# A change to a kernel

A Trainium2 kernel in raw Bass. Each change is traced through the code before it is run; then its result is given, and at the end why.

## The inputs

The reference program's inputs, by name, type and shape:

~~~text
x: float32 [64, 128, 384]
adj: float32 [64, 128, 128]
L0_gnn_Wq: float32 [384, 384]
L0_gnn_bq: float32 [384]
L0_gnn_Wk: float32 [384, 384]
L0_gnn_bk: float32 [384]
L0_gnn_Wv: float32 [384, 384]
L0_gnn_bv: float32 [384]
L0_gnn_beta: float32 []
L1_gnn_Wl: float32 [2, 384, 384]
L1_gnn_bl: float32 [2, 384]
L1_gnn_Ws: float32 [2, 384, 384]
L1_gnn_bs: float32 [2, 384]
L1_gnn_Wr: float32 [2, 384, 384]
L1_gnn_br: float32 [2, 384]
L1_gnn_ln_w: float32 [2, 384]
L1_gnn_ln_b: float32 [2, 384]
L2_gnn_Wq: float32 [384, 384]
L2_gnn_Wk: float32 [384, 384]
L2_gnn_Wv: float32 [384, 384]
L2_gnn_bv: float32 [384]
L2_gnn_Wo: float32 [384, 384]
L2_gnn_bo: float32 [384]
L3_gnn_W_left: float32 [384, 384]
L3_gnn_b_left: float32 [384]
L3_gnn_W_self: float32 [384, 384]
L3_gnn_b_self: float32 [384]
L3_gnn_W_right: float32 [384, 384]
L3_gnn_b_right: float32 [384]
L3_gnn_gamma: float32 [384]
L3_gnn_beta: float32 [384]
~~~

## The kernel

This version passes the check below. Parts that the changes do not touch are left out, as marked.

~~~python
import concourse.bass as bass
from concourse import mybir
from contextlib import ExitStack
FP32 = mybir.dt.float32
FP32R = mybir.dt.float32r
ALU = mybir.AluOpType
ACT = mybir.ActivationFunctionType
AX = mybir.AxisListType
def hold(eng, sem, value):
    if isinstance(value, int) and value <= 0:
        return
    eng.wait_ge(sem, value)
def build(nc: bass.Bass, t, out: bass.AP):
    GRAPHS, N, D = t["x"].shape
    PAIRS = GRAPHS // 2
# ... lines 16 to 30 left out
    PHASES = [
        dict(kind="attention", k=0, p=0, r=0, src=t["x"], res=t["x"], dst=h[0], masked=True,
# ... lines 33 to 41 left out
        dict(kind="attention", k=1, p=3, r=2, src=h[2], res=h[2], dst=h[3], masked=False,
# ... lines 43 to 54 left out
    with ctx:
# ... lines 56 to 159 left out
        y_stats_ready, y_mv_ready, y_var_ready, y_rstd_ready = sem("y_stats_ready"), sem("y_mv_ready"), sem("y_var_ready"), sem("y_rstd_ready")
        result_ready = sem("result_ready")
# ... lines 162 to 168 left out
        rcp_ready, scale_ready, prob_ready = sem("rcp_ready"), sem("scale_ready"), sem("prob_ready")
# ... lines 170 to 174 left out
        weighted_ready = sem("weighted_ready")
# ... lines 176 to 232 left out
        def rows_of(ph, j):
            if isinstance(j, int) and j >= PAIRS:
                return (PHASES[ph["p"] + 1], j - PAIRS) if ph["p"] + 1 < len(PHASES) else (None, None)
            return ph, j
# ... lines 237 to 242 left out
        def is_first(i):
            return isinstance(i, int) and i == 0
        @block.sync
        def _(sp):
# ... lines 247 to 264 left out
            def load_adj(ph, j, s):
                user, at = (ph, j - 2) if not isinstance(j, int) or j >= 2 or ph["p"] == 0 else (PHASES[ph["p"] - 1], j - 2 + PAIRS)
                if user["kind"] == "attention" and user["masked"]:
# ... lines 268 to 276 left out
            def store(ph, i, g):
                sp.wait_ge(result_ready, 2 * (i + PAIRS * ph["p"]) + g + 1)
# ... lines 279 to 290 left out
            for ph in PHASES:
                if ph["r"] is not None:
                    load_res(ph, 0, 0)
                def step(i, s):
                    nph, nj = rows_of(ph, i + 2)
                    if ph["kind"] == "attention":
                        if not is_last(i):
                            load_x(*rows_of(ph, i + 3), 1 - s)
                    elif nph:
                        load_x(nph, nj, s)
                    if is_first(i):
# ... lines 302 to 318 left out
        def _(pe):
# ... lines 320 to 327 left out
            def attention(ph):
                k, ws = ph["k"], ph["p"] % 2
                before = PHASES[ph["p"] - 1] if ph["p"] else None
# ... lines 331 to 362 left out
                def scores(I, s, g, first=False):
# ... lines 364 to 366 left out
                    elif first and before:
                        pe.wait_ge(self_ready, 2 * PAIRS * (before["k"] + 1))
# ... lines 369 to 380 left out
                def transpose_prob(I, g, groups):
                    n = 2 * I + g
                    for r in groups:
                        if ph["masked"]:
# ... lines 385 to 397 left out
                def weigh_values(I, R0, s, g, first=False):
                    n = 2 * I + g
                    if first and before:
                        pe.wait_ge(c_sum_ready, 2 * PAIRS * (before["k"] + 1))
                    if g == 0:
                        await_first_probT(I, 1)
                        await_first_probT(I, 3)
                    else:
                        pe.wait_ge(probT_ready, 6 * (I + 1))
                    pe.wait_ge(v_ready, n + 1)
                    hold(pe, res_used, R0 + g - 1)
                    for m in range(C):
                        for r in range(R):
                            e = m * 128 + r * HD
                            last = nc.tensor.matmul(PAIR_BANKS[g][r * HD:(r + 1) * HD, m * 128:(m + 1) * 128],
                                                    v[s][:, g, e:e + HD], prob[g][:, r, m, :], start=True, stop=True)
                    last.then_inc(att_in_psum, 1)
                def mix_heads(I, g):
                    n = 2 * I + g
                    pe.wait_ge(att_ready, n + 1)
                    if ph["masked"]:
                        for c in range(C):
                            last = nc.tensor.transpose(PAIR_BANKS[g][:, c * 128:(c + 1) * 128], attT[g][:, c, :], ident[:, :])
                    else:
                        pe.wait_ge(att_lo_ready, n + 1 - 2 * PAIRS * k)
                        att = {"hi": attT_hi[g], "lo": attT_lo[g]}
                        steps = [(a, b, c) for c in range(C) for a, b in (("hi", "hi"), ("hi", "lo"), ("lo", "hi"))]
                        for x, (a, b, c) in enumerate(steps):
                            last = nc.tensor.matmul(PAIR_BANKS[g][:, 0:D], att[a][:, c, :], w[b][:, 3, c, :],
                                                    start=x == 0, stop=x == len(steps) - 1)
                    last.then_inc(mixed_in_psum, 1)
                def step(i, s, main=True):
                    I, J, o = i + PAIRS * k, i + 1 + PAIRS * k, 1 - s
                    R0 = 2 * (i + PAIRS * ph["r"])
                    opening = not is_last(i)
                    start = isinstance(i, int) and i == -1
                    P0 = PAIRS * ph["p"]
                    if start and before:
                        pe.wait_ge(dT_ready, 2 * PAIRS * (before["k"] + 1))
                    q_free = [[(v_ready, 2 * J - 1)], [(v_ready, 2 * J)]]
                    whole, none, some = (0, 3 * C), (0, 0), 2 * C
                    def q_of_high():
                        pe.wait_ge(xT_hi_ready, i + 2 + P0)
                        opening_qk(o, 0, q_in_psum, q_free, start, ((0, some), none, none))
                    if opening and main and ph["masked"]:
# ... lines 443 to 453 stand in the diff
                        opening_qk(o, 0, q_in_psum, q_free, start, ((some, 3 * C), whole, whole))
                    if is_last(i):
                        pe.wait_ge(v_ready, 2 * PAIRS * (k + 1))
                        for g in range(2):
                            products_of_rows(PHASES[ph["p"] + 1], 0, g)
                    if main:
                        scores(I, s, 1)
                    if start:
                        await_weight(1)
                    if opening:
                        opening_qk(o, 1, k_in_psum, [[(q_ready, 2 * J + 1)], [(q_ready, 2 * J + 2)]])
                    if start:
                        await_weight(2)
                    if ph["masked"]:
                        if main:
                            transpose_prob(I, 0, range(R))
                        if opening:
# ... lines 471 to 479 stand in the diff
                        if opening:
                            opening_v(J, o, 0)
                        if main:
                            transpose_prob(I, 0, (2, 3))
                        if opening:
                            opening_v(J, o, 1)
                        if main:
                            weigh_values(I, R0, s, 0, is_first(i))
                            transpose_prob(I, 1, range(R))
                            if is_first(i):
                                await_weight(3)
# ... lines 491 to 498 stand in the diff
                w = {"hi": w_hi[ws], "lo": w_lo[ws]}
                ring = {("left", 0): 0, ("right", 0): 1, ("self", 0): 2, ("left", 1): 3, ("right", 1): 0, ("self", 1): 1}
                def project(i, I, s, g, first):
                    xT = {"hi": xT_hi[s], "lo": xT_lo[s]}
                    pe.wait_ge(xT_hi_ready, i + 1 + PAIRS * ph["p"])
                    pe.wait_ge(xT_lo_ready, i + 1 + PAIRS * ph["p"])
                    frees = {("left", 0): (sides_ready, 4 * I), ("right", 0): (self_ready, 2 * I),
                             ("self", 0): (self_ready, 2 * I - 1), ("left", 1): (sides_ready, 4 * I - 1),
                             ("right", 1): (sides_ready, 4 * I + 1), ("self", 1): (sides_ready, 4 * I + 2)}
                    for weight, which in enumerate(("left", "right", "self")):
                        hold(pe, *frees[which, g])
                        dst = RING_BANKS[ring[which, g]][:, 0:D]
                        if first:
                            pe.wait_ge(w_hi_ready, blocks_before(ph["p"]) + C * (weight + 1))
                            pe.wait_ge(w_lo_ready, blocks_before(ph["p"]) + C * (weight + 1))
                        steps = [(a, b, c) for c in range(C) for a, b in (("hi", "hi"), ("hi", "lo"), ("lo", "hi"))]
                        for x, (a, b, c) in enumerate(steps):
                            last = nc.tensor.matmul(dst, xT[a][:, c, g * N:(g + 1) * N], w[b][:, weight, c, :],
                                                    start=x == 0, stop=x == len(steps) - 1)
                        last.then_inc(proj_in_psum, 1)
                def transpose_delta(I, g):
                    n = 2 * I + g
                    pe.wait_ge(delta_ready, n + 1)
                    nc.tensor.transpose(U_BANKS[g][:, 0:N], delta[g][:, :], ident[:, :]).then_inc(dT_in_psum, 1)
                def context(I, g, first):
                    n = 2 * I + g
                    if first and before["kind"] == "attention":
                        pe.wait_ge(res_used, 2 * PAIRS * (before["r"] + 1) - 1 + g)
                    hold(pe, c_sum_ready, n - 1)
                    dst = CTX_BANKS[g][:, 0:D]
                    if g == 1:
# ... lines 530 to 543 left out
                def step(i, s):
                    I, o = i + PAIRS * k, 1 - s
                    if not (is_first(i) and before["kind"] == "attention"):
                        products_of_rows(ph, i, 0)
                        products_of_rows(ph, i, 1)
                    project(i, I, s, 0, is_first(i))
# ... lines 550 to 552 left out
                    context(I, 0, is_first(i))
                    context(I, 1, is_first(i))
# ... lines 555 to 559 left out
        def _(act):
# ... lines 561 to 577 left out
            def rows_high(ph, j, s):
                if ph is None:
                    return
                act.wait_ge(rows_transposed, j + 1 + PAIRS * ph["p"])
                user, at = previous_rows(ph, j, 2)
                if user and user["kind"] == "attention":
                    act.wait_ge(v_in_psum, 2 * (at + 1 + PAIRS * user["k"]))
                elif user:
                    act.wait_ge(proj_in_psum, 6 * (at + 1 + PAIRS * user["k"]))
                nc.scalar.activation(xT_hi[s][:, :, :], hT[:, :, :], ACT.Copy).then_inc(xT_hi_ready, 1)
# ... lines 588 to 597 left out
            def normalise_rows(ph, i, g):
                act.wait_ge(z_shift_ready, 2 * (i + PAIRS * (ph["k"] - 1)) + g + 1)
                hold(act, stored[g], 16 * (i + PAIRS * ph["p"]))
                nc.scalar.activation(y_out[g][:, :], y[g][:, :], ACT.Identity, bias=z_shift[g][:, 0:1],
                                     scale=z_rstd[g][:, 0:1]).then_inc(result_ready, 1)
# ... lines 603 to 607 left out
            def attention(ph):
                k, p = ph["k"], ph["p"]
                def opening_q(J, s, halves):
                    for half in halves:
# ... lines 612 to 615 left out
                        if ph["masked"]:
# ... lines 617 to 625 left out
                    act.wait_ge(k_in_psum, 2 * J + half + 1)
                    if half == 0:
                        hold(act, scores_in_psum, 2 * J - 2)
                    ms = ((0, 1), (2,))[half]
                    nc.scalar.activation(kT[s][:, ms[0]:ms[-1] + 1, :],
                                         PROJ_BANKS[half][:, 0:len(ms) * G2].rearrange("p (m q) -> p m q", q=G2),
                                         ACT.Copy).then_inc(k_ready, 1)
                def exps(I, g, groups):
                    n = 2 * I + g
                    for r in groups:
                        act.wait_ge(scores_ready, R * n + r + 1)
                        if r == 0:
                            hold(act, att_in_psum, n - 1)
                        for m in range(C):
                            hd = r * C + m
                            last = nc.scalar.activation(prob[g][:, r, m, :], score[g][:, r, m, :], ACT.Exp,
                                                        bias=neg_max[g][:, hd:hd + 1], scale=-1.0, accum_out=p_sum[g][:, hd:hd + 1])
                        last.then_inc(exp_ready, 1)
                def copy_probT(I, g):
                    n = 2 * I + g
                    for r in range(2 if g == 0 else R):
                        act.wait_ge(probT_in_psum, R * n + r + 1)
                        nc.scalar.activation(prob[g][:, r], SCORE_BANKS[r][:, 0:D].rearrange("p (m q) -> p m q", m=C),
                                             ACT.Copy).then_inc(probT_ready, 1)
                def copy_att(I, g):
                    n = 2 * I + g
                    act.wait_ge(att_in_psum, n + 1)
                    hold(act, mixed_in_psum, n - 1)
                    dst = attT[g] if ph["masked"] else attT_hi[g]
                    nc.scalar.activation(dst[:, :, :], PAIR_BANKS[g][:, 0:D].rearrange("p (c q) -> p c q", c=C),
                                         ACT.Copy).then_inc(att_ready, 1)
                def step(i, s, main=True):
# ... lines 658 to 665 stand in the diff
                        split_weights(0, range(C * len(ph["weights"])))
                        act.wait_ge(bq_ready, 1)
                    if main and ph["masked"]:
                        split_weights(p + 1, split_here(p + 1, i))
                    if main:
                        exps(I, 0, (0,))
                    if ph["masked"]:
                        if opening:
                            opening_q(J, o, (0,))
                        if main:
                            exps(I, 0, (1,))
                        if opening:
                            opening_q(J, o, (1,))
                        if main:
                            exps(I, 0, (2, 3))
                            exps(I, 1, (0, 1))
                    else:
                        if main:
                            exps(I, 0, (1, 2))
                        if opening:
                            opening_q(J, o, (0,))
                        if main:
                            exps(I, 0, (3,))
                        if opening:
                            opening_q(J, o, (1,))
                        if not main:
                            close_convolution(PHASES[p - 1])
                        if main:
                            exps(I, 1, (0,))
                        if opening:
                            opening_k(J, o, 0)
                        if main:
                            exps(I, 1, (1,))
                        if opening:
                            opening_k(J, o, 1)
                    if not main:
                        rows_high(ph, 1, 1)
# ... lines 703 to 719 stand in the diff
                def exp_u(I, g):
                    n = 2 * I + g
                    act.wait_ge(u_bias_ready, n + 1)
                    hold(act, delta_ready, n - 1)
                    hold(act, den_ready, n - 1)
                    nc.scalar.activation(u_exp[g][:, :], U_BANKS[g][:, 0:N], ACT.Exp, bias=u_bias[g][:, 0:1],
                                         scale=SCALE_GCN, accum_out=u_sum[g][:, 0:1]).then_inc(u_exp_ready, 1)
                def copy_self(I, g):
                    n = 2 * I + g
                    act.wait_ge(proj_in_psum, 3 * n + 3)
                    hold(act, c_sum_ready, n - 1)
                    nc.scalar.activation(h_self[g], RING_BANKS[2 - g][:, 0:D], ACT.Copy,
                                         scale=d_diag[g][:, 0:1]).then_inc(self_ready, 1)
                def side_high(I, x):
                    act.wait_ge(sides_ready, 4 * I + x + 1)
                    nc.scalar.activation(side_hi[:, x, :], (h_left[0], h_right[0])[x], ACT.Copy).then_inc(sides_hi_ready, 1)
                def delta_high(I):
                    act.wait_ge(dT_ready, 2 * I + 1)
                    nc.scalar.activation(dT_hi[:, :, :], dT[0][:, :, :], ACT.Copy).then_inc(dT_hi_ready, 1)
                def relu(cph, i, g):
                    act.wait_ge(c_out_ready, 2 * (i + PAIRS * cph["k"]) + g + 1)
                    hold(act, stored[g], 16 * (i + PAIRS * cph["p"]))
                    nc.scalar.activation(y_out[g][:, :], c_out[g], ACT.Relu).then_inc(result_ready, 1)
                def step(i, s, main=True):
                    I, J = i + PAIRS * k, i + 1 + PAIRS * k
                    cph, ci = closed_by(ph, i)
                    resid = cph and cph["r"] is not None
                    if main:
                        if cph:
                            square_context(cph, ci, 1)
                        exp_u(I, 0)
                        exp_u(I, 1)
                        rows_high(*rows_of(ph, i + 1), 1 - s)
# ... lines 753 to 768 left out
                    if main:
# ... lines 770 to 774 left out
            rows_high(PHASES[0], 0, 0)
# ... lines 776 to 778 left out
        def _(dve):
# ... lines 780 to 818 left out
            def transpose_rows(ph, j, s):
                if ph is None:
                    return
                J = j + PAIRS * ph["p"]
                dve.wait_ge(x_loaded[s], 4 * slot_count(J, s))
                hold(dve, xT_lo_ready, J)
                user, at = previous_rows(ph, j, 1)
                if user and user["kind"] == "gcn":
                    dve.wait_ge(u_in_psum, 2 * (at + 1 + PAIRS * user["k"]))
                nc.vector.transpose(hT[:, :, :].rearrange("p c q -> p (c q)"),
                                    x_in[s][:, :, :, :].rearrange("p c n e -> p (c n e)")).then_inc(rows_transposed, 1)
# ... lines 830 to 835 left out
            def row_stats(ph, i, g):
                dve.wait_ge(res_used, 2 * (i + PAIRS * ph["r"]) + g + 1)
                nc.vector.bn_stats(y_stats[g][:, :], y[g][:, :]).then_inc(y_stats_ready, 1)
            def row_mean(ph, i, g):
                n = 2 * (i + PAIRS * ph["k"]) + g
                dve.wait_ge(consts_set, CONSTS)
                dve.wait_ge(y_stats_ready, n + 1)
                nc.vector.bn_aggr(y_mv[g][:, :], y_stats[g][:, :]).then_inc(y_mv_ready, 1)
            def normalise(ph, i, g):
                n = 2 * (i + PAIRS * ph["k"]) + g
                dve.wait_ge(y_rstd_ready, n + 1)
                dve.wait_ge(y_mv_ready, n + 1)
                hold(dve, stored[g], 16 * (i + PAIRS * ph["p"]))
                nc.vector.tensor_scalar(y_out[g][:, :], y[g][:, :], y_mv[g][:, 0:1], y_rstd[g][:, 0:1],
                                        ALU.subtract, ALU.mult).then_inc(result_ready, 1)
            def attention(ph):
# ... lines 852 to 873 left out
                def take_scores(I, s, g, r):
                    n = 2 * I + g
                    if r == 0:
                        if ph["masked"]:
# ... lines 878 to 883 left out
                    added = s_add[s] if ph["masked"] else adj_in[s]
                    for m in range(C):
                        hd = r * C + m
                        last = nc.vector.tensor_tensor_reduce(
                            score[g][:, r, m, :], SCORE_BANKS[r][:, m * 128:(m + 1) * 128], added[:, g, :],
                            -1.0 if ph["masked"] else -2.0, LARGEST, ALU.add, ALU.min, neg_max[g][:, hd:hd + 1])
# ... lines 890 to 901 left out
                    dve.wait_ge(exp_ready, R * n + (half + 1) * R // 2)
                    if half == 0:
                        hold(dve, scale_ready, 3 * (i - 1) + 2 + g)
                    nc.vector.reciprocal(p_rcp[g][:, heads], p_sum[g][:, heads]).then_inc(rcp_ready, 1)
                def rcp_of_all(I, g):
                    n = 2 * I + g
                    dve.wait_ge(exp_ready, R * (n + 1))
                    nc.vector.reciprocal(p_rcp[g][:, :], p_sum[g][:, :]).then_inc(rcp_ready, 2)
                def scale_last_half(i):
                    g, H = 1, HEADS // 2
                    dve.wait_ge(gate_ready, 2 * i + 2)
                    dve.wait_ge(rcp_ready, 2 * (2 * (i + PAIRS * k) + 2))
                    nc.vector.tensor_tensor(p_scale[g][:, H:], p_gate[g][:, H:], p_rcp[g][:, H:], ALU.mult).then_inc(last_scale_ready, 1)
                    dve.wait_ge(last_scale_ready, i + 1)
                    heads = prob[g][:, :, :, :].rearrange("p r m q -> p (r m) q")[:, H:, :]
                    nc.vector.tensor_tensor(heads, heads, p_scale[g][:, H:].unsqueeze(2).to_broadcast([128, H, N]),
                                            ALU.mult).then_inc(last_prob_ready, 1)
                def copy_probT_rest(I):
                    for r in (2, 3):
                        dve.wait_ge(probT_in_psum, R * 2 * I + r + 1)
                        nc.vector.tensor_copy(prob[0][:, r], SCORE_BANKS[r][:, 0:D].rearrange("p (m q) -> p m q", m=C)
                                              ).then_inc(probT_rest_ready, 1)
                def att_low(I, g):
                    n = 2 * I + g
                    dve.wait_ge(att_ready, n + 1)
                    nc.vector.tensor_tensor(attT_lo[g][:, :, :],
                                            PAIR_BANKS[g][:, 0:D].rearrange("p (c q) -> p c q", c=C),
                                            attT_hi[g][:, :, :].bitcast(FP32), ALU.subtract).then_inc(att_lo_ready, 1)
                def residual(i, I, s, g):
                    n, R0 = 2 * I + g, i + PAIRS * ph["r"]
                    dve.wait_ge(mixed_in_psum, n + 1)
                    dve.wait_ge(res_loaded[s], slot_count(R0, s))
# ... lines 934 to 939 stand in the diff
                            ALU.mult).then_inc(weighted_ready, 1)
                        dve.wait_ge(weighted_ready, n + 1)
                        sums = y[g][:, :]
                    else:
                        dve.wait_ge(bo_added, i + 1)
                    nc.vector.tensor_tensor(y[g][:, :], sums, x_res[s][:, g, :], ALU.add).then_inc(res_used, 1)
                def step(i, s, main=True):
                    I, J, o = i + PAIRS * k, i + 1 + PAIRS * k, 1 - s
                    opening, closing, start = not is_last(i), main and not is_first(i), not main
                    if start:
                        if p > 0:
                            close_convolution(PHASES[p - 1])
                        if ph["masked"]:
                            split_weights(0, range(C * len(ph["weights"])))
                            dve.wait_ge(cols_loaded, 16 * 3)
                            nc.vector.tensor_scalar(bq_scaled[:, :], bq_col[:, :], SCALE_L0, None, ALU.mult).then_inc(bq_ready, 1)
                            opening_mask(0, J, o)
                            opening_k(J, o, 0)
                            opening_k(J, o, 1)
                        transpose_rows(ph, 1, 1)
                        if ph["masked"]:
# ... lines 961 to 982 stand in the diff
                        if opening:
                            opening_mask(i + 1, J, o)
                            opening_v(J, o, 1)
# ... lines 986 to 995 stand in the diff
                        take_scores(I, s, 0, 0)
                        take_scores(I, s, 0, 1)
                        if closing:
                            normalise(ph, i - 1, 0)
                        take_scores(I, s, 0, 2)
                        take_scores(I, s, 0, 3)
                        gate_rows(i, I, 0)
                        softmax_rcp(i, I, 0, 0)
                        prepare(p + 1, i, 1)
                        take_scores(I, s, 1, 0)
                        take_scores(I, s, 1, 1)
                        softmax_rcp(i, I, 0, 1)
                        take_scores(I, s, 1, 2)
                        take_scores(I, s, 1, 3)
                        if closing:
                            residual(i - 1, I - 1, o, 1)
                        gate_rows(i, I, 1)
                        softmax_rcp(i, I, 1, 0)
                        if opening:
                            opening_v(J, o, 0)
                        copy_probT_rest(I)
                        if closing:
                            row_stats(ph, i - 1, 1)
                        softmax_rcp(i, I, 1, 1)
                        scale_last_half(i)
                        att_low(I, 0)
                        if opening:
                            opening_v(J, o, 1)
                        if closing:
                            row_mean(ph, i - 1, 1)
                        if opening:
                            transpose_rows(*rows_of(ph, i + 2), s)
                        if closing:
                            normalise(ph, i - 1, 1)
                        residual(i, I, s, 0)
                        row_stats(ph, i, 0)
                        row_mean(ph, i, 0)
                step(-1, 1, main=False)
# ... lines 1034 to 1043 stand in the diff
                dve.wait_ge(ctx_in_psum, n + 1)
                dve.wait_ge(biased_ready, n + 1)
                nc.vector.tensor_tensor(c_sum[g], CTX_BANKS[g][:, 0:D], h_self[g], ALU.add).then_inc(c_sum_ready, 1)
            def apply_gain(ph, i, g):
                n = 2 * (i + PAIRS * ph["k"]) + g
                dve.wait_ge(c_sum_ready, n + 1)
                nc.vector.tensor_tensor(c_gain[g], c_sum[g], vec[ph["p"] % 2][:, GAIN, :], ALU.mult).then_inc(c_gain_ready, 1)
            def scale_and_shift(ph, i, g):
                n = 2 * (i + PAIRS * ph["k"]) + g
                dve.wait_ge(c_gain_ready, n + 1)
                dve.wait_ge(c_rs_step, 3 * (n + 1))
                if ph["r"] is None:
                    hold(dve, result_ready, 2 * (i - 1 + PAIRS * ph["p"]) + g + 1)
                nc.vector.scalar_tensor_tensor(c_out[g], c_gain[g], c_rs[g][:, 2:3], vec[ph["p"] % 2][:, SHIFT, :],
                                               ALU.mult, ALU.add).then_inc(c_out_ready, 1)
            def relu_and_residual(ph, i, s, g):
                if ph["r"] is None:
                    return
                dve.wait_ge(c_out_ready, 2 * (i + PAIRS * ph["k"]) + g + 1)
                dve.wait_ge(res_loaded[s], slot_count(i + PAIRS * ph["r"], s))
                dve.wait_ge(result_ready, 2 * (i - 1 + PAIRS * ph["p"]) + g + 1)
                nc.vector.scalar_tensor_tensor(y[g][:, :], c_out[g], 0.0, x_res[s][:, g, :],
                                               ALU.max, ALU.add, accum_out=z_sum[g][:, 0:1]).then_inc(res_used, 1)
            def row_negmean(ph, i, g):
                dve.wait_ge(res_used, 2 * (i + PAIRS * ph["r"]) + g + 1)
                nc.vector.tensor_scalar(z_bias[g][:, :], z_sum[g][:, :], -float(D) ** -1.5, None, ALU.mult)
                nc.vector.tensor_scalar(z_negmean[g][:, :], z_sum[g][:, :], -1.0 / D, None,
                                        ALU.mult).then_inc(z_negmean_ready, 1)
            def close_convolution(ph):
                i, s = PAIRS - 1, 1
                for g in range(2):
                    apply_gain(ph, i, g)
# ... lines 1076 to 1079 left out
            def convolution(ph):
# ... lines 1081 to 1145 left out
                def step(i, s, main=True):
                    I, J, o = i + PAIRS * k, i + 1 + PAIRS * k, 1 - s
                    if main:
# ... lines 1149 to 1156 left out
                        transpose_rows(*rows_of(ph, i + 1), o)
# ... lines 1158 to 1190 left out
                        rows_low(*rows_of(ph, i + 1), o)
# ... lines 1192 to 1210 left out
        def _(pool):
# ... lines 1212 to 1217 left out
            def make_rstd(ph, i, g):
                n = 2 * (i + PAIRS * ph["k"]) + g
                pool.wait_ge(y_mv_ready, n + 1)
                nc.gpsimd.tensor_tensor(y_var[g][:, :], y_mv[g][:, 1:2], ln_eps[:, :], ALU.add).then_inc(y_var_ready, 1)
                pool.wait_ge(y_var_ready, n + 1)
                hold(pool, result_ready, 2 * (i + PAIRS * ph["p"]) + g - 1)
                nc.gpsimd.tensor_tensor(y_rstd[g][:, :], y_var[g][:, :], minus_half[:, :], ALU.pow).then_inc(y_rstd_ready, 1)
            def attention(ph):
                k, p, vs = ph["k"], ph["p"], ph["p"] % 2
                def add_bo(i, s):
                    pool.wait_ge(res_loaded[s], slot_count(i + PAIRS * ph["r"], s))
                    nc.gpsimd.tensor_tensor(x_res[s][:, :, :], x_res[s][:, :, :],
                                            vec[vs][:, 1, :].unsqueeze(1).to_broadcast([128, 2, D]),
                                            ALU.add).then_inc(bo_added, 1)
                def scale_prob(i, I, g):
                    heads = prob[g][:, :, :, :].rearrange("p r m q -> p (r m) q")
                    H = HEADS // 2
                    for half in range(2 - g):
                        part = slice(half * H, (half + 1) * H)
                        if half == 0:
                            pool.wait_ge(gate_ready, 2 * i + g + 1)
                        pool.wait_ge(rcp_ready, 2 * (2 * I + g) + half + 1)
                        nc.gpsimd.tensor_tensor(p_scale[g][:, part], p_gate[g][:, part], p_rcp[g][:, part],
                                                ALU.mult).then_inc(scale_ready, 1)
                        pool.wait_ge(scale_ready, 3 * i + 2 * g + half + 1)
                        nc.gpsimd.tensor_tensor(heads[:, part, :], heads[:, part, :],
                                                p_scale[g][:, part].unsqueeze(2).to_broadcast([128, H, N]),
                                                ALU.mult).then_inc(prob_ready, 1)
                def step(i, s, main=True):
                    I, J, o = i + PAIRS * k, i + 1 + PAIRS * k, 1 - s
                    if main:
                        if not ph["masked"]:
# ... lines 1250 to 1261 stand in the diff
                I = i + PAIRS * ph["k"]
                n = 2 * I + g
                pool.wait_ge(c_var_ready, n + 1)
                pool.wait_ge(d_eps_ready, I + 1)
                hold(pool, c_out_ready, n - 1)
                rs = c_rs[g]
                nc.gpsimd.tensor_tensor(rs[:, 0:1], c_var[g][:, 0:1], d_eps[s][:, g:g + 1], ALU.add).then_inc(c_rs_step, 1)
                pool.wait_ge(c_rs_step, 3 * n + 1)
                nc.gpsimd.tensor_tensor(rs[:, 1:2], rs[:, 0:1], minus_half[:, :], ALU.pow).then_inc(c_rs_step, 1)
                pool.wait_ge(c_rs_step, 3 * n + 2)
                pool.wait_ge(d_sign_ready, I + 1)
                nc.gpsimd.tensor_tensor(rs[:, 2:3], rs[:, 1:2], d_sign[s][:, g:g + 1], ALU.mult).then_inc(c_rs_step, 1)
            def row_scale(ph, i, g):
                n = 2 * (i + PAIRS * (ph["k"] - 1)) + g
                pool.wait_ge(z_squares_ready, n + 1)
                nc.gpsimd.tensor_tensor(z_var[g][:, :], z_squares[g][:, :], ln_eps[:, :], ALU.add).then_inc(z_var_ready, 1)
                pool.wait_ge(z_var_ready, n + 1)
                hold(pool, result_ready, 2 * (i + PAIRS * ph["p"]) + g - 1)
                nc.gpsimd.tensor_tensor(z_rstd[g][:, :], z_var[g][:, :], minus_half[:, :], ALU.pow).then_inc(z_rstd_ready, 1)
                pool.wait_ge(z_rstd_ready, n + 1)
                nc.gpsimd.tensor_tensor(z_shift[g][:, :], z_negmean[g][:, :], z_rstd[g][:, :], ALU.mult).then_inc(z_shift_ready, 1)
            def close_convolution(ph, i, s):
                for g in range(2):
                    row_factor(ph, i, s, g)
                if ph["r"] is not None:
                    for g in range(2):
                        row_scale(ph, i, g)
            def convolution(ph):
                def step(i, s):
                    cph, ci = closed_by(ph, i)
                    if cph:
# ... lines 1293 to 1299 stand in the diff
            fills = ((ident[:, :], 0.0), (triangles[:, :, :], 1.0), (minus_half[:, :], -0.5), (ln_eps[:, :], LN_EPS))
            for tile, value in fills:
                nc.gpsimd.memset(tile, value).then_inc(consts_set, 1)
            pool.wait_ge(consts_set, len(fills))
            for tile, op, fill, sign in ((ident[:, :], ALU.not_equal, 1.0, 1), (triangles[:, 0, :], ALU.is_gt, 0.0, 1),
                                         (triangles[:, 1, :], ALU.is_gt, 0.0, -1)):
                nc.gpsimd.affine_select(out=tile, in_=tile, compare_op=op, fill=fill, base=0,
                                        pattern=[[-sign, 128]], channel_multiplier=sign).then_inc(consts_set, 1)
            pool.wait_ge(consts_set, CONSTS)
            V = 0
            for ph in PHASES:
                V += len(ph["vectors"])
                pool.wait_ge(vec_loaded, 16 * V)
                (attention if ph["kind"] == "attention" else convolution)(ph)
_TRANSPOSED = ["L1_gnn_Wl", "L1_gnn_Ws", "L1_gnn_Wr", "L2_gnn_Wq", "L2_gnn_Wk", "L2_gnn_Wv", "L2_gnn_Wo",
               "L3_gnn_W_left", "L3_gnn_W_self", "L3_gnn_W_right"]
def kernel(**inputs):
    import numpy as _np
    import concourse.bacc as _bacc
    from concourse import mybir as _mybir
    from concourse.bass_utils import run_bass_kernel_spmd as _run
    nc = _bacc.Bacc("TRN2", target_bir_lowering=False, num_devices=1)
    arrays, aps = {}, {}
    for name, a in inputs.items():
        a = _np.asarray(a)
        if name in _TRANSPOSED:
            a = _np.swapaxes(a, -1, -2)
        a = _np.ascontiguousarray(a.reshape(a.shape or (1,)))
        arrays[f"in_{name}"] = a
        aps[name] = nc.dram_tensor(f"in_{name}", a.shape, _mybir.dt.from_np(a.dtype), kind="ExternalInput").ap()
    out = nc.dram_tensor("out_dram", inputs["x"].shape, _mybir.dt.float32, kind="ExternalOutput").ap()
    build(nc, aps, out)
    r = _run(nc, [arrays], core_ids=[0])
    return r.results[0]["out_dram"]
~~~

## The check

Each version is built for the chip and then run in the instruction-level simulator with its race detector on. The run must end, and the outputs must be finite and agree with the reference within bounds. A version can fail by a data race, a semaphore race, a deadlock, NaN or inf, wrong values, a read of memory that it has not written, or a refusal by the build. The simulator fills memory that was never written with NaN and refuses most reads of bytes that still belong to an earlier tile.

## Change 1, to the kernel above

~~~diff
--- before.py
+++ after.py
@@ -443,11 +443,15 @@
                         q_of_high()
                     if main:
                         if not is_first(i):
+                            if ph["masked"]:
+                                weigh_values(I - 1, R0 - 2, o, 0)
                             weigh_values(I - 1, R0 - 2, o, 1)
                         scores(I, s, 0, is_first(i))
                     if opening and not (main and ph["masked"]):
                         q_of_high()
                     if main and not is_first(i):
+                        if ph["masked"]:
+                            mix_heads(I - 1, 0)
                         mix_heads(I - 1, 1)
                     if opening:
                         pe.wait_ge(xT_lo_ready, i + 2 + P0)
@@ -471,9 +475,7 @@
                             opening_v(J, o, 0)
                             opening_v(J, o, 1)
                         if main:
-                            weigh_values(I, R0, s, 0, is_first(i))
                             transpose_prob(I, 1, range(R))
-                            mix_heads(I, 0)
                     else:
                         if main:
                             transpose_prob(I, 0, (0, 1))
@@ -491,8 +493,10 @@
                             mix_heads(I, 0)
                 step(-1, 1, main=False)
                 run_pairs(pe, step)
-                weigh_values(PAIRS * (k + 1) - 1, 2 * (PAIRS * (ph["r"] + 1) - 1), 1, 1)
-                mix_heads(PAIRS * (k + 1) - 1, 1)
+                for g in range(0 if ph["masked"] else 1, 2):
+                    weigh_values(PAIRS * (k + 1) - 1, 2 * (PAIRS * (ph["r"] + 1) - 1), 1, g)
+                for g in range(0 if ph["masked"] else 1, 2):
+                    mix_heads(PAIRS * (k + 1) - 1, g)
             def convolution(ph):
                 k, ws = ph["k"], ph["p"] % 2
                 before = PHASES[ph["p"] - 1]
@@ -658,8 +662,12 @@
                     I, J, o = i + PAIRS * k, i + 1 + PAIRS * k, 1 - s
                     opening = not is_last(i)
                     closing = main and not is_first(i)
+                    if closing and ph["masked"]:
+                        copy_att(I - 1, 0)
                     if closing:
                         copy_att(I - 1, 1)
+                    if main and opening and ph["masked"]:
+                        rows_high(*rows_of(ph, i + 2), s)
                     if not main and p > 0:
                         square_context(PHASES[p - 1], PAIRS - 1, 1)
                     if not main and p == 0:
@@ -703,17 +711,17 @@
                     if main:
                         exps(I, 1, (2,))
                         copy_probT(I, 0)
-                        if opening and ph["masked"]:
-                            rows_high(*rows_of(ph, i + 2), s)
                         exps(I, 1, (3,))
                         if not ph["masked"]:
                             split_weights(p + 1, split_here(p + 1, i))
-                        copy_att(I, 0)
+                            copy_att(I, 0)
                         copy_probT(I, 1)
                         if opening and not ph["masked"]:
                             rows_high(*rows_of(ph, i + 2), s)
                 step(-1, 1, main=False)
                 run_pairs(act, step, PAIRS)
+                if ph["masked"]:
+                    copy_att(PAIRS * (k + 1) - 1, 0)
                 copy_att(PAIRS * (k + 1) - 1, 1)
             def convolution(ph):
                 k, p = ph["k"], ph["p"]
@@ -934,6 +942,7 @@
                     sums = PAIR_BANKS[g][:, 0:D]
                     if ph["masked"]:
                         dve.wait_ge(rcp_ready, 2 * (n + 1))
+                        hold(dve, result_ready, 2 * (i - 1 + PAIRS * ph["p"]) + g + 1)
                         nc.vector.tensor_tensor(
                             y[g][:, :].rearrange("p (m r d) -> p m r d", m=C, r=R), sums.rearrange("p (m r d) -> p m r d", m=C, r=R),
                             p_rcp[g][:, :].rearrange("p (r m) -> p m r", m=C).unsqueeze(3).to_broadcast([128, C, R, HD]),
@@ -961,22 +970,27 @@
                             dve.wait_ge(vec_loaded, 16 * len(ph["vectors"]))
                         opening_v(J, o, 0)
                         opening_v(J, o, 1)
+                        if ph["masked"]:
+                            transpose_rows(ph, 2, 0)
                     elif ph["masked"]:
                         for r in range(R):
                             take_scores(I, s, 0, r)
                         if closing:
-                            normalise(ph, i - 1, 0)
+                            residual(i - 1, I - 1, o, 0)
                             residual(i - 1, I - 1, o, 1)
                         for r in range(R):
                             take_scores(I, s, 1, r)
                         if opening:
                             opening_k(J, o, 0)
                             opening_k(J, o, 1)
-                            transpose_rows(*rows_of(ph, i + 2), s)
+                        if i + 3 <= PAIRS:
+                            transpose_rows(*rows_of(ph, i + 3), o)
                         copy_probT_rest(I)
                         if closing:
-                            row_stats(ph, i - 1, 1)
-                            row_mean(ph, i - 1, 1)
+                            for g in range(2):
+                                row_stats(ph, i - 1, g)
+                            for g in range(2):
+                                row_mean(ph, i - 1, g)
                         if opening:
                             opening_v(J, o, 0)
                         rcp_of_all(I, 0)
@@ -986,10 +1000,8 @@
                         prepare(p + 1, i)
                         rcp_of_all(I, 1)
                         if closing:
-                            normalise(ph, i - 1, 1)
-                        residual(i, I, s, 0)
-                        row_stats(ph, i, 0)
-                        row_mean(ph, i, 0)
+                            for g in range(2):
+                                normalise(ph, i - 1, g)
                     else:
                         if closing:
                             att_low(I - 1, 1)
@@ -1034,10 +1046,17 @@
                 run_pairs(dve, step, PAIRS)
                 if not ph["masked"]:
                     att_low(PAIRS * (k + 1) - 1, 1)
-                normalise(ph, PAIRS - 1, 0)
+                if ph["masked"]:
+                    residual(PAIRS - 1, PAIRS * (k + 1) - 1, 1, 0)
+                    row_stats(ph, PAIRS - 1, 0)
+                    row_mean(ph, PAIRS - 1, 0)
+                else:
+                    normalise(ph, PAIRS - 1, 0)
                 residual(PAIRS - 1, PAIRS * (k + 1) - 1, 1, 1)
                 row_stats(ph, PAIRS - 1, 1)
                 row_mean(ph, PAIRS - 1, 1)
+                if ph["masked"]:
+                    normalise(ph, PAIRS - 1, 0)
                 normalise(ph, PAIRS - 1, 1)
             def sum_context(ph, i, g):
                 n = 2 * (i + PAIRS * ph["k"]) + g
@@ -1250,12 +1269,15 @@
                             scale_prob(i, I, 0)
                             add_bo(i, s)
                             scale_prob(i, I, 1)
-                        if not is_first(i):
-                            make_rstd(ph, i - 1, 1)
+                            if not is_first(i):
+                                make_rstd(ph, i - 1, 1)
                     if not is_last(i):
                         rows_low(*rows_of(ph, i + 2), s)
-                    if main:
+                    if main and not ph["masked"]:
                         make_rstd(ph, i, 0)
+                    if main and ph["masked"] and not is_first(i):
+                        for g in range(2):
+                            make_rstd(ph, i - 1, g)
                 step(-1, 1, main=False)
                 run_pairs(pool, step)
             def row_factor(ph, i, s, g):
@@ -1293,7 +1315,8 @@
                         close_convolution(cph, ci, 1 - s)
                 before = PHASES[ph["p"] - 1]
                 if before["kind"] == "attention":
-                    make_rstd(before, PAIRS - 1, 1)
+                    for g in range(0 if before["masked"] else 1, 2):
+                        make_rstd(before, PAIRS - 1, g)
                 run_pairs(pool, step)
                 if ph["p"] + 1 == len(PHASES) or PHASES[ph["p"] + 1]["kind"] == "attention":
                     close_convolution(ph, PAIRS - 1, 1)
~~~

### Trace

1. Hunks in order.
 - PE step: masked `weigh_values(I-1,…,0)` and `mix_heads(I-1,0)` move to the next trip (PAIR_BANKS[0], `att_in_psum`, `mixed_in_psum`).
 - PE masked tail: loses `weigh_values(I,…,0)` and `mix_heads(I,0)`.
 - PE end: both g are drained.
 - ACT: `copy_att(·,0)` moves to the next trip, `rows_high` moves early, and one copy is added at the end.
 - DVE `residual`: new hold on `result_ready`.
 - DVE step: row 2 is transposed in the start trip, then row i+3 each trip. Residual, stats, mean and normalise of graph 0 are deferred.
 - DVE end: order for graph 0.
 - Pool: masked `make_rstd` handles both graphs one trip later, and also at the convolution's start.

2. Counts on PE. `att_in_psum` still rises in the order (0,0),(0,1),(1,0). At trip i the exps of graph 0 hold `att_in_psum, n - 1` = 2I-1, which is exactly `weigh_values(I-1,0)`. PE issues that before `scores(I,s,0)`, so prob[0] is not overwritten early and no cycle forms. For graph 1 the hold is 2I, which is `weigh_values(I-1,1)`. Both match.

3. PAIR_BANKS[0] reuse. The call passes R0-2, so at trip 2 graph 0 holds `res_used` ≥ 2-1 = 1, the residual of pair 0, graph 0. DVE issues it in trip 1. In trip 1 the hold value is -1 and is skipped. `mix_heads(I-1,0)` waits for `att_ready` 2(I-1)+1, which is `copy_att(I-1,0)`, so the bank's reader has finished. ACT reads, PE writes and DVE reads of this bank are chained by semaphores.

4. v slots. `weigh_values(I-1,…,o,0)` reads v[o], and the same trip's `opening_v(J,o,·)` refills v[o]. PE issues the projection after the weighing, and DVE's drain needs the projection. The Trainium skill states that matmuls complete in program order, so `v_in_psum` implies that the weighing has ended. This presumes that the DVE drain waits on `v_in_psum`. The drain's body is left out, but graph 1 already depended on the same order.

5. The removed block's waits. Old `weigh_values(I,…,0)` stood before `transpose_prob(I,1,range(R))` and carried `await_first_probT(I, 1)` and `(I, 3)`. Those prove that SCORE_BANKS 0..3 of graph 0 were copied out. Does graph 1's transpose now overwrite banks still being copied? ACT issues exps(I,1) for r = 0, 1 and 2 before `copy_probT(I,0)`, so an `exp_ready` wait alone would not protect bank 0. The deciding lines, 385 to 397 of `transpose_prob`, are left out. The helper takes a general r, which fits a per-bank use there, but the print neither shows nor excludes it. This stays an open data-race possibility.

6. Rows. The start trip transposes rows 1 and 2. Trips 0 to PAIRS-3 transpose rows 3 to PAIRS, the last being row 0 of the next phase, so none is missing or doubled. Slots: trip 0 uses o=1 for row 3. SP trip 0 loads `rows_of(ph, 3)` into 1-s = 1, so they match. Row 2 goes to slot 0.

7. hT is single. Transposing row 3 holds `xT_lo_ready` 3, meaning `rows_low` of row 2, which is Pool's first work in trip 0. It depends on `rows_high` of row 2. ACT now issues that early in trip 0, waiting for `rows_transposed` 3 (done in the start trip) and `v_in_psum` 2 (PE's start trip). In a middle trip, i=3, row 6 waits for row 5's low part. ACT needs row 5 transposed in trip 2 and v of row 3 from PE's trip 2. Before `rows_high`, ACT needs `att_in_psum` from weighings at the head of PE's trip 3. These need only trip-2 copies, so no cycle appears.

8. Start trip: DVE's row 2 waits for the low part of row 1, hence `rows_high(ph,1,1)` in ACT's start trip. ACT gets there after its q and k drains, which need PE products of row 0 only. This terminates.

9. SP. DVE's trip i now waits for SP's trip-i load instead of trip i-1's. If SP's trip i-1 stored pair i-1, its `result_ready` would come from the end of DVE's trip i, and a deadlock would follow. The store's place is in left-out lines 302 to 318. The `if is_first(i)` there suggests that trip i stores pair i-1. SP's trip i-1 would then need `normalise(i-2,·)`, which ends DVE's trip i-1.

10. Next phase's row 0: DVE transposes it in trip PAIRS-3. Its source appears to be the store of pair 0, produced at the end of DVE's trip 1. With PAIRS=4 that would be a cycle inside trip 1. PAIRS is GRAPHS // 2 = 32 here. If stores lag as in step 9, the old load at the head of SP's trip PAIRS-3 already needed pair 0 stored in SP's trip 1, so PAIRS would exceed 4 for the passing code. With an even PAIRS of 6 or more the order is satisfied.

11. `i + 3 <= PAIRS` needs a Python integer. DVE calls `run_pairs(dve, step, PAIRS)` and uses i in `prepare(p + 1, i)`, which is consistent with full unrolling. The helper's body is left out.

12. y and its statistics. `residual(i-1,…,0)` writes y[0] after holding `result_ready` 2(i-2)+1, the `normalise(i-2,0)` that ended the previous trip. At i=1 the hold is ≤ 0 for both graphs. `row_stats` waits for `res_used`, and means wait for `y_stats_ready`, in the order graph 0, graph 1. Pool's `make_rstd(i-1,g)` holds `result_ready` 2(i-1)+g-1, again `normalise(i-2,g)`. Normalise waits for rstd. The counts agree. p_rcp[0] is read by the residual before `rcp_of_all(I,0)` in the same trip, so its data is still pair i-1's.

13. Cross-engine order: Pool's trip i runs `rows_low(i+2)` before the rstd work, while DVE transposes row i+3 before its means. Pool's preceding rstd work is for pair i-2, whose means came in DVE's trip i-1. No circular wait remains.

14. End of phase. PE drains both graphs, ACT copies 0 then 1, and DVE does residual, stats and mean 0, then 1, then normalises. Pool's convolution start makes both rstd. `context` waits for `res_used` 2·PAIRS-1+g, which still identifies g in order. The x_res slot is o in the loop and 1 at the end, matching graph 1's old use.

15. Weighing. No printed line fails, and the counts of the deferred chain agree. The riskiest access is graph 1's prob transpose into SCORE_BANKS without the waits of the removed weighing. Its closing line would be a per-bank `await_first_probT` in `transpose_prob`, which is not printed. After that comes the tighter row pipeline, closed for hT by `hold(dve, xT_lo_ready, J)`. The forecast is a pass, with a data race on those banks as the leading alternative and a deadlock in the load and store order behind it.

Verdict before the run: it passes the check (chance of passing: 66 in 100).

### Result

The version passed the check. It also gave the right result on a Trainium2 chip.

## Why change 1 passed

A near version failed with a data race:

~~~text
RaceCondition: Single-core race (core 0)
WRITE(y0) without proper synchronization with prior op READ(y0) which is DVE instruction #156, but this WRITE is only synchronized with DVE instructions through #153.
Prior Instruction I-12237 : DVE TensorScalarPtr wait:S[y_mv_ready]>=1 out=[dt.float32@y_out0_set:[[384, 128], [1, 384]]] in=[dt.float32@y0_set:[[384, 128], [1, 384]], dt.float32@y_mv0_set:[[2, 128], [1, 1]], dt.float32@y_rstd0_set:[[1, 128], [1, 1]]] op0=AluOpType.subtract reverse0=False op1=AluOpType.mult reverse1=False apply_transpose=False is_tensor_scalar_addr=False is_scalar_tensor_tensor=False is_tensor_tensor_scan=False negate_second_output=False  update:S[result_ready]++1
[cut]
~~~

From that version to this one:

~~~diff
--- before.py
+++ after.py
@@ -943,4 +943,5 @@
                     if ph["masked"]:
                         dve.wait_ge(rcp_ready, 2 * (n + 1))
+                        hold(dve, result_ready, 2 * (i - 1 + PAIRS * ph["p"]) + g + 1)
                         nc.vector.tensor_tensor(
                             y[g][:, :].rearrange("p (m r d) -> p m r d", m=C, r=R), sums.rearrange("p (m r d) -> p m r d", m=C, r=R),
~~~

The riskiest spot is the reuse of `y[0]` and `y[1]`. `normalise` now ends a masked trip, and the next trip's `residual` rewrites the same tiles. Before the change, `normalise(ph, i - 1, 0)` was followed by `residual(i - 1, I - 1, o, 1)`. The wait in `row_stats`, `dve.wait_ge(res_used, …)`, met that later increment before `residual(i, I, s, 0)` wrote. `y[1]` was covered the same way by graph 0's residual and stats. The change moves those waits ahead of both normalises, so they no longer cover the read of `y[0]`.

`hold(dve, result_ready, 2 * (i - 1 + PAIRS * ph["p"]) + g + 1)` closes the gap. In phase 0, `residual(1, …, 0)` waits for 1, set by `normalise(ph, 0, 0)`, and graph 1 waits for 2. Pair 0 gives -1 and 0, which `hold` skips.

Without that line the message reports a write of y0 synchronized with DVE only through #153, while the read is #156. That read's `y_mv_ready` >= 1 and `y_mv0` identify pair 0, graph 0. The writer's instruction is cut; it is likely the masked multiply of `residual(1, …, 0)` in trip 2.

The message supplies the deciding rule: DVE issue order alone does not order this write after that read. The near version on a chip: not run.

The trace in hindsight. Step 12 decided it: it gives the new hold as 2(i-2)+1, the `normalise(i-2,0)` that ended the previous trip, and that count is right. It did not say that the old `row_stats` wait had been doing this work, and step 15 named a different access as riskiest.

Step 8 is false: "after its q and k drains". In the masked branch ACT runs only `opening_q`; DVE runs `opening_k`. Step 7's "These need only trip-2 copies" is too narrow: the weighings in PE's trip 3 also wait for `v_ready` and hold `res_used` 3 and 4, which the residuals of pair 1 in DVE's trip 2 set. Those waits are also met before trip 3, so its conclusion stands.

Steps 4, 5, 9, 10 and 11 rested on left-out lines. The pass settles, for these shapes in the simulator, step 5's open race on the score banks and the deadlock doubts of steps 9 and 10.

To carry over. When a deferred reader moves to the end of a trip and the next trip rewrites its tile on the same engine, list which wait used to fall between the two, and check that another wait from which the reader's completion follows, for instance one on the increment of the reader or of a later compute instruction of that engine, replaces it with the right count, or that an explicit drain does.
